# A change to a kernel

A Trainium2 kernel in raw Bass. Each change is traced through the code before it is run; then its result is given, and at the end why.

## The inputs

The reference program's inputs, by name, type and shape:

~~~text
x: float32 [2, 1024, 2048]
pos_BxS: int32 [2, 1024]
ctx_1024: float32 [2, 2048, 512]
g_xattn: float32 [1]
g_ffn: float32 [1]
L0_xattn_attn_read_w: float32 [512, 3, 4]
L0_xattn_attn_read_g: float32 [1536]
L0_xattn_attn_read_b: float32 [1536]
L0_xattn_qkv_w: float32 [3, 512, 512]
L0_xattn_attn_wod_w: float32 [520, 512]
L0_xattn_attn_wab_w: float32 [112, 512]
L0_xattn_attn_wab_b: float32 [112]
L0_xattn_attn_du_w: float32 [512, 8]
L0_xattn_attn_du_b: float32 [512]
L0_xattn_mlp_read_w: float32 [512, 2, 4]
L0_xattn_mlp_read_g: float32 [1024]
L0_xattn_mlp_read_b: float32 [1024]
L0_xattn_mlp_wod_w: float32 [520, 2048]
L0_xattn_mlp_wab_w: float32 [112, 2048]
L0_xattn_mlp_wab_b: float32 [112]
L0_xattn_mlp_du_w: float32 [512, 8]
L0_xattn_mlp_du_b: float32 [512]
L0_ffn_sign: float32 [2048, 2048]
L0_ffn_scale: float32 []
~~~

## The kernel

This version passes the check below. Parts that the changes do not touch are left out, as marked.

~~~python
from contextlib import ExitStack
import concourse.bass as bass
from concourse import mybir
F32 = mybir.dt.float32
F32R = mybir.dt.float32r
I32 = mybir.dt.int32
ALU = mybir.AluOpType
ACT = mybir.ActivationFunctionType
AX = mybir.AxisListType
P = 128
B, L = 2, 1024
H, C = 512, 4
D = H * C
NF = D // P
HC = H // P
NH, HD = 16, 32
# ... lines 17 to 20 left out
T = 512
NB = B * L // T
TT = T // P
KT = L // P
NA = (C - 1) * RH
ROWS = 128
HALF = ROWS // 2
WALL = H + ROWS
# ... lines 29 to 32 left out
class Count:
    def __init__(self, ctx, nc, name, per=1, unit=1, credit=0):
        self.sem = ctx.enter_context(nc.semaphore(name))
        self.per, self.unit, self.credit = per, unit, credit
    def at(self, i=0, k=1):
        assert not isinstance(k, int) or k * self.unit + self.credit > 0, "a wait's value stays positive"
        return i * (self.per * self.unit) + (k * self.unit + self.credit)
class Chain:
    def __init__(self, count):
        self.count, self.sem, self.step = count, count.sem, 0
# ... lines 43 to 52 left out
def setup_phase(nc, io, t):
    with ExitStack() as ctx:
        def ev(name, **k):
            return Count(ctx, nc, "s0_" + name, **k)
# ... lines 57 to 59 left out
        ang = ctx.enter_context(nc.sbuf_tensor("ang", [P, 2, B * KT, HD // 2], F32))
        turns = ctx.enter_context(nc.sbuf_tensor("turns", [P, 2, B * KT, HD // 2], F32))
# ... lines 62 to 65 left out
        loaded = ev("loaded", unit=16)
# ... lines 67 to 71 left out
        with nc.Block() as block:
# ... lines 73 to 77 left out
            def _(eng):
                for dst, src in loads:
                    eng.dma_start(dst, src).then_inc(loaded.sem, loaded.unit)
                eng.wait_ge(loaded.sem, loaded.at(k=len(loads)))
            @block.vector
            def _(eng):
# ... lines 84 to 90 left out
                eng.wait_ge(loaded.sem, loaded.at(k=len(loads)))
                eng.tensor_copy(pos_f[:], pos_i[:]).then_inc(dve_order.sem, 1)
                eng.wait_ge(dve_order.sem, dve_order.next(0))
                pb = pos_f[:].unsqueeze(2).to_broadcast([P, B * KT, HD // 2])
                ib = inv[:].unsqueeze(1).to_broadcast([P, B * KT, HD // 2])
# ... lines 96 to 140 left out
            def _(eng):
# ... lines 142 to 147 left out
                eng.wait_ge(loaded.sem, loaded.at(k=len(loads)))
# ... lines 149 to 158 left out
def read_phase(nc, io, t):
    with ExitStack() as ctx:
        def ev(name, **k):
            return Count(ctx, nc, "s1_" + name, **k)
# ... lines 163 to 169 stand in the diff
        ZH = [sb("ZH", [P, HC, T], F32R), nc.alloc_sbuf_tensor_at("ZH_last", [P, HC, T], F32R, offset=t["x_at"])]
        ZL = [sb("ZL", [P, HC, T], F32R), nc.alloc_sbuf_tensor_at("ZL_last", [P, HC, T], F32R, offset=t["x_at"] + 4 * HC * T)]
        R = sb("R", [P, 4, T])
        RT = sb("RT", [P, H])
        OUT = sb("OUT", [P, TT, H])
# ... lines 175 to 179 left out
        w_in, w_high, w_low = ev("w_in", per=4, unit=16), ev("w_high", per=3), ev("w_low", per=3)
        RAW = [SQY[:]] + [nc.alloc_sbuf_tensor_at(f"w_raw{o}", [P, HC, T], F32, offset=z_at + (o - 1) * 4 * HC * T)[:] for o in (1, 2)]
        def weights(k, o):
            return t[k][:, o * HC * H:(o + 1) * HC * H].rearrange("p (a n) -> p a n", a=HC)
        def z_place(n, s):
            return 1 if (n, s) == (NB - 1, 1) else 0
        xn_out = [ev(f"xn_out{a}", per=C, unit=16) for a in range(2)]
        xm, xv = ev("xm", per=2), ev("xv", per=HC + 1)
# ... lines 188 to 192 left out
        ys, z, zl = ev("ys", per=3), ev("z_and_high", per=6), ev("zl", per=3)
        X_COPIED, X_SQUARED, X_RSTD = (1, HC + 2), 2, HC + 3
        X_SCALED = HC
# ... lines 196 to 202 stand in the diff
        with nc.Block() as block:
            @block.gpsimd
            def _(eng):
                eng.wait_ge(w_in.sem, w_in.at(0, 4))
                for c in range(C):
                    eng.dma_start(*rows_of_x(t, io["x_c"], c, 1)).then_inc(x_in[1].sem, x_in[1].unit)
                for n in range(2, NB):
# ... lines 210 to 215 left out
            def _(eng):
                def store(n, s, tt):
                    if s:
                        eng.wait_ge(qk_ready.sem, qk_ready.at(n, (s - 1) * TT + tt + 1))
                    else:
                        eng.wait_ge(pjv_used.sem, pjv_used.at(n, tt + 1))
                    b, h = n // (L // T), n % (L // T)
                    eng.dma_start(io["qkv_s"][:, OUTPUT[s], b * (NH // 2):(b + 1) * (NH // 2), h * TT + tt:h * TT + tt + 1, :],
                                  OUT[:, tt].rearrange("p (h a d) -> p h a d", h=NH // 2, a=1)).then_inc(stored[tt].sem, stored[tt].unit)
                eng.wait_ge(x_in[0].sem, x_in[0].at(0, C))
                eng.dma_start(t["read1"][:], io["read1"]).then_inc(w_in.sem, w_in.unit)
                for o in range(3):
                    eng.dma_start(RAW[o], io["qkv"][:, o * HC * H:(o + 1) * HC * H].rearrange("p (a n) -> p a n", a=HC)).then_inc(w_in.sem, w_in.unit)
                for n in range(NB + 1):
                    for tt in range(TT if n else 0):
                        store(n - 1, 0, tt)
                    if n < NB:
                        eng.wait_ge(xn.sem, xn.at(n, X_SCALED + HC))
# ... lines 234 to 246 stand in the diff
                    for j in range(4):
                        mm = eng.matmul(ps[j * (P // 4):(j + 1) * (P // 4), bank], weights(j), tiles[:, j], start=start, stop=stop,
                                        skip_group_check=True)
# ... lines 250 to 252 left out
                def x_mean(n):
                    eng.wait_ge(x_in[n % 2].sem, x_in[n % 2].at(n // 2, C))
                    past(eng, x_act, n - 1, X_RSTD)
# ... lines 256 to 261 left out
                def x_var(n, g):
# ... lines 263 to 265 left out
                    quarters(XS, lambda j: t["ones_p"][:], SQX[g % 2], g == 0, g == HC - 1).then_inc(xv.sem, xv.unit)
                def x_var_close(n):
                    eng.wait_ge(x_act.sem, x_act.at(n, X_COPIED[1]))
                    close(XS, 0, xv)
                def read(n, s):
                    for hc in range(HC):
                        eng.wait_ge(xn.sem, xn.at(n, X_SCALED + hc + 1))
                        past(eng, y_in, n, s * HC + hc - 1)
                        if n + s + hc == 0:
                            eng.wait_ge(w_in.sem, w_in.at(0, 4))
                        quarters(RD[hc % 2], lambda j: t["read1"][:, 4 * hc + j, OUTPUT[s]], X[:, n % 2, 4 * hc:4 * hc + 4], True, True
                                 ).then_inc(rd.sem, rd.unit)
                def y_mean(n, s):
                    eng.wait_ge(y_in.sem, y_in.at(n, (s + 1) * HC))
                    past(eng, yc, n, s)
# ... lines 281 to 284 left out
                def y_var(n, s):
                    eng.wait_ge(y_act.sem, y_act.at(n, 3 * s + Y_SQUARED))
                    past(eng, y_act, n, 3 * s)
# ... lines 288 to 291 left out
                def project(n, s, first=0, last=TT):
# ... lines 293 to 298 left out
                    for tt in range(first, last):
                        k = s * TT + tt
                        bank = PJ[(n * 3 * TT + k) % NP]
                        before = (n * 3 * TT + k - NP) % (3 * TT)
                        m = n if k >= NP else n - 1
                        if before < TT:
                            past(eng, pjv_used, m, before + 1)
                        else:
                            past(eng, pjq_used, m, before - TT + 1)
                        step = 0
                        for ic in range(HC):
                            for zz, ww in ((ZH, "qkv_h"), (ZL, "qkv_h"), (ZH, "qkv_l")):
                                mm = eng.matmul(ps[:, bank], zz[place][:, ic, tt * P:(tt + 1) * P], t[ww][:, bass.ts(o * HC + ic, H)],
# ... lines 312 to 342 left out
                for n in range(1, NB + 1):
                    now, new = n < NB, n + 1 < NB
# ... lines 345 to 385 left out
            def _(eng):
# ... lines 387 to 393 left out
                def high(o):
                    eng.wait_ge(w_in.sem, w_in.at(0, 4))
                    eng.activation(weights("qkv_h", o), RAW[o], ACT.Copy).then_inc(w_high.sem, w_high.unit)
                def x_copy(n, k):
                    if k == 1:
                        eng.wait_ge(xm.sem, xm.at(n, 1))
                    else:
                        eng.wait_ge(xv.sem, xv.at(n, HC))
                    eng.activation(R[:, 0], ps[:, XS], ACT.Copy).then_inc(x_act.sem, x_act.unit)
                def x_square(n, g):
                    eng.wait_ge(xn.sem, xn.at(n, g + 1))
                    if g >= 2:
                        eng.wait_ge(xv.sem, xv.at(n, g - 1))
                    eng.activation(SQX[g % 2][:], X[:, n % 2, 4 * g:4 * g + 4], ACT.Square).then_inc(x_act.sem, x_act.unit)
                def x_rstd(n):
                    eng.wait_ge(xv.sem, xv.at(n, HC + 1))
# ... lines 410 to 436 left out
                def z_high(n, s):
# ... lines 438 to 440 left out
                    if z_place(n, s):
                        eng.wait_ge(xn_out[0].sem, xn_out[0].at(NB // 2 - 1, C))
                        eng.wait_ge(rd.sem, rd.at(NB - 2, 3 * HC))
# ... lines 444 to 446 left out
                def v_out(n, tt):
                    eng.wait_ge(pj.sem, pj.at(n, tt + 1))
                    past(eng, stored[tt], n - 1, 3)
                    eng.activation(OUT[:, tt], ps[:, PJ[(n * 3 * TT + tt) % NP]], ACT.Copy).then_inc(pjv_used.sem, pjv_used.unit)
# ... lines 451 to 541 left out
            def _(eng):
                def low(o):
# ... lines 544 to 566 left out
                def rope(n, s, tt):
                    k = s * TT + tt
                    eng.wait_ge(pj.sem, pj.at(n, k + 1))
                    src = ps[:, PJ[(n * 3 * TT + k) % NP]].rearrange("p (h d) -> p h d", h=NH)
                    tile = slice(n * TT + tt, n * TT + tt + 1)
                    cos = t["cos"][:, tile, :].to_broadcast([P, NH, HD])
                    sin = t["sin"][:, tile, :].to_broadcast([P, NH, HD])
                    a = OUT[:, tt].rearrange("p (h d) -> p h d", h=NH)
                    b = RT[:].rearrange("p (h d) -> p h d", h=NH)
                    hf = HD // 2
                    past(eng, qk_ready, n, k - TT)
                    eng.wait_ge(stored[tt].sem, stored[tt].at(n, s))
                    eng.tensor_tensor(a, src, cos, ALU.mult)
                    eng.tensor_tensor(b[:, :, 0:hf], src[:, :, hf:HD], sin[:, :, 0:hf], ALU.mult)
                    eng.tensor_tensor(b[:, :, hf:HD], src[:, :, 0:hf], sin[:, :, hf:HD], ALU.mult).then_inc(pjq_used.sem, pjq_used.unit)
                    eng.wait_ge(pjq_used.sem, pjq_used.at(n, k - TT + 1))
                    eng.tensor_tensor(OUT[:, tt], OUT[:, tt], RT[:], ALU.add).then_inc(qk_ready.sem, qk_ready.unit)
# ... lines 584 to 587 left out
                for o in range(3):
                    low(o)
# ... lines 590 to 599 left out
                for n in range(1, NB + 1):
                    now, new = n < NB, n + 1 < NB
# ... lines 602 to 626 left out
                    for tt in range(TT):
                        rope(n - 1, 2, tt)
# ... lines 629 to 631 left out
def attention_phase(nc, io, t):
    with ExitStack() as ctx:
        def ev(name, **k):
            return Count(ctx, nc, "s2_" + name, **k)
# ... lines 636 to 642 stand in the diff
        VO = [sb(f"v_ones{a}", [P, KT, 2, 2 * HD]) for a in range(2)]
        zeros = sb("zeros", [P, KT, 2, HD])
        MAXES = sb("maxes", [P, 2, KT, 2])
        NM = sb("neg_max", [P, 2, KT], F32R)
        NPT = 3
        PT = [sb(f"probs{a}", [P, 2, T]) for a in range(NPT)]
        RC = sb("recip", [P, 2, T])
        OT = [sb(f"heads_out{a}", [P, L]) for a in range(2)]
        ones = sb("ones_row", [STACK + 1, L])
        HF = NF // 2
        SIGN = [sb(f"sign_raw{a}", [P, HF, P]) for a in range(2)]
        SIGN_H, SIGN_L = ([sb(f"sign_{k}{a}", [P, HF, P], F32R) for a in range(2)] for k in ("high", "low"))
        APART, ONE, OTHER = sb("apart", [P, 2 * PAIRS]), sb("one", [P, 1]), sb("other", [P, 4])
        SIZE = sb("sign_low_size", [P, HF * P])
        WIDE = (2 * HC * P, WALL)
        WRAW = [sb(f"weight_raw{a}", [P, WIDE[a]]) for a in range(2)]
        WSPLIT = [sb(f"weight_split{a}", [P, 2, WIDE[a]], F32R) for a in range(2)]
        araw_at = (nc.sbuf_base + 31) // 32 * 32
        ARAW, ASPLIT = sb("wall_raw", [P, HC, WALL]), sb("wall_split", [P, HC, 2, WALL], F32R)
        ps = ctx.enter_context(nc.psum_tensor("ps2", [P, 8, 512], F32))
        TURN, MX, SC, O = (0, 1), (2, 3), 4, (6, 7)
        YH, YL = (nc.alloc_sbuf_tensor_at(f"y_first_{n}", [P, HC, T], F32R, offset=st_at + (6 * k + 2) * 4 * L) for k, n in enumerate(("high", "low")))
        YIN = ARAW[:, :, 0:T]
        ERAW = nc.alloc_sbuf_tensor_at("expand_raw", [ROWS, NX, P], F32, offset=araw_at)
# ... lines 667 to 669 left out
        MXP = [(e, q, a, min((q + 1) * P - a, T)) for e in range(2) for q in range(KT) for a in range(0, (q + 1) * P, T)]
        SCP = [(h, k, max(k * P, h * T), (h + 1) * T - max(k * P, h * T))
               for h in range(L // T) for k in range((h + 1) * TT)]
        NMX, NSC = len(MXP), len(SCP)
        HMX = NMX // 2
        last_of = [max(p for p, x in enumerate(SCP) if x[0] == h) + 1 for h in range(L // T)]
        loaded = [ev(f"loaded_{n}", unit=16) for n in "qkv"]
        high, low, v_in = ev("high", per=4), ev("low", per=2), ev("v_in")
# ... lines 678 to 684 left out
        stored = [ev(f"stored{a}", per=2, unit=16) for a in range(2)]
# ... lines 686 to 696 left out
        def past(eng, count, i, k=1):
            if i * count.per + k > 0:
                eng.wait_ge(count.sem, count.at(i, k) if k > 0 else count.at(0, i * count.per + k))
# ... lines 700 to 702 left out
        def front(n):
            return 0 <= n < PAIRS
        with nc.Block() as block:
            @block.sync
            def _(eng):
                def load(o, n):
                    eng.dma_start(G[o][:], io["qkv_s"][:, o, n:n + 1]).then_inc(loaded[o].sem, loaded[o].unit)
# ... lines 710 to 722 left out
                def store_heads(n):
                    eng.wait_ge(o_out.sem, o_out.at(n, 4))
                    for e in range(2):
                        eng.dma_start(io["y_s"][n * 2 + e:n * 2 + e + 1].rearrange("a d t -> (a d) t"), OT[n % 2][64 * e:64 * e + HD]
                                      ).then_inc(stored[n % 2].sem, stored[n % 2].unit)
                def load_operands(n):
                    eng.wait_ge(high.sem, high.at(n - 1, 4))
# ... lines 730 to 737 stand in the diff
                load_operands(1)
                eng.wait_ge(ones_in.sem, ones_in.at(k=2))
                for a in range(3):
# ... lines 741 to 744 left out
                for n in range(PAIRS + 1):
                    if front(n + 1):
                        eng.wait_ge(v_in.sem, v_in.at(n))
                        load(2, n + 1)
                    if n >= 2:
                        store_heads(n - 2)
                    if n == PAIRS - 4:
                        for a in range(2):
                            eng.wait_ge(stored[a].sem, stored[a].at(PAIRS // 4 - 1, 2))
                        eng.wait_ge(wall_expand_y_cut.sem, wall_expand_y_cut.at(k=4))
                        eng.dma_start(YIN, io["y_v"][:, 0:HC, 0:T]).then_inc(const_y_in.sem, const_y_in.unit)
                    if front(n):
# ... lines 757 to 762 stand in the diff
                        store_weights(1, n)
                        if n == 1:
                            eng.wait_ge(wall_expand_y_cut.sem, wall_expand_y_cut.at(k=2))
# ... lines 766 to 769 left out
                store_heads(PAIRS - 1)
                eng.wait_ge(wall_out.sem, wall_out.at())
                eng.wait_ge(const_y_in.sem, const_y_in.at(k=len(consts) + 2))
                for a in range(2):
                    eng.wait_ge(stored[a].sem, stored[a].at(PAIRS // 2 - 1, 2))
                    eng.wait_ge(sign_out[a].sem, sign_out[a].at(PAIRS - 1, 2))
                    eng.wait_ge(weight_out[a].sem, weight_out[a].at(PAIRS - 1))
            @block.gpsimd
            def _(eng):
                for a in range(2):
                    eng.memset(VO[a][:], 1.0)
                eng.memset(zeros[:], 0.0)
                eng.memset(MAXES[:], -3e38)
# ... lines 783 to 789 stand in the diff
                    eng.wait_ge(sign_in[e].sem, sign_in[e].at(n))
                    past(eng, sign_out[e], n - 1, 2)
                    eng.tensor_tensor(SIGN_H[e][:], SIGN[e][:], ONE[:].unsqueeze(2).to_broadcast([P, HF, P]), ALU.mult).then_inc(probed.sem, probed.unit)
                    eng.wait_ge(probed.sem, probed.at(n, 2 * e + 1))
                    past(eng, judged, n - 1, e + 1)
                    eng.tensor_tensor(SIGN_L[e][:], SIGN[e][:], SIGN_H[e][:].bitcast(F32), ALU.subtract).then_inc(probed.sem, probed.unit)
                def cut_weights(n, e):
                    eng.wait_ge(weight_in[e].sem, weight_in[e].at(n))
                    past(eng, weight_out[e], n - 1)
# ... lines 799 to 801 left out
                for n in range(PAIRS):
                    take_v(n)
                    if n == 2:
                        eng.wait_ge(const_y_in.sem, const_y_in.at(k=len(consts) + 1))
                        eng.tensor_tensor(t["expand"][:], ERAW[:], ONE[:].unsqueeze(2).to_broadcast([ROWS, NX, P]), ALU.mult).then_inc(wall_expand_y_cut.sem, wall_expand_y_cut.unit)
# ... lines 807 to 810 left out
                    if n == PAIRS - 1:
                        eng.wait_ge(const_y_in.sem, const_y_in.at(k=len(consts) + 2))
                        eng.wait_ge(sc.sem, sc.at(n - 2, 2 * NSC))
                        eng.tensor_tensor(YH[:], YIN, ONE[:].unsqueeze(2).to_broadcast([P, HC, T]), ALU.mult).then_inc(wall_expand_y_cut.sem, wall_expand_y_cut.unit)
                        eng.wait_ge(wall_expand_y_cut.sem, wall_expand_y_cut.at(k=5))
                        eng.tensor_tensor(YL[:], YIN, YH[:].bitcast(F32), ALU.subtract).then_inc(wall_expand_y_cut.sem, wall_expand_y_cut.unit)
                    for e in range(2):
# ... lines 818 to 823 stand in the diff
                        eng.tensor_tensor(ASPLIT[:, :, 1], ARAW[:], ASPLIT[:, :, 0].bitcast(F32), ALU.subtract).then_inc(wall_expand_y_cut.sem, wall_expand_y_cut.unit)
            @block.tensor
            def _(eng):
                def turn(n, j):
                    e, which, half = j // 4, j // 2 % 2, j % 2
                    if j in (0, 2):
                        eng.wait_ge(high.sem, high.at(n, j + 2))
                        eng.wait_ge(low.sem, low.at(n, j // 2 + 1))
                    if j == 0:
                        past(eng, (row_dve, row_act)[half], n - 1, 1)
                    elif j == 1:
                        past(eng, (row_dve, row_act)[half], n - 1, 1)
                    elif j < 6:
                        past(eng, (tr_dve, tr_act)[half], n, j // 2)
                    else:
                        past(eng, (tr_dve, tr_act)[half], n, 3)
                        past(eng, (row_dve, row_act)[half], n - 1, 2)
                    for tt in range(TT):
                        mm = eng.transpose(ps[0:STACK, TURN[half], tt * P:(tt + 1) * P].bitcast(F32R),
                                           S[which][:, half * TT + tt, e], t["ident_r"][:])
                    mm.then_inc(tr.sem, tr.unit)
                def maxima(n, m):
# ... lines 846 to 849 left out
                    past(eng, mx_read, n, m - 1)
# ... lines 851 to 858 left out
                def rows(n, e):
                    eng.wait_ge(nm.sem, nm.at(n, e + 1))
                    for half in range(2):
                        if e == 0:
                            past(eng, (tr_dve, tr_act)[half], n, 4)
                        elif front(n + 1):
                            past(eng, (tr_dve, tr_act)[half], n + 1, 3)
                        else:
                            past(eng, (row_dve, row_act)[half], n, 1)
                        for c in range(TT):
                            mm = eng.matmul(ps[0:1, TURN[half], c * P:(c + 1) * P], NM[:, e, half * TT + c:half * TT + c + 1], t["ident_r"][:],
                                            start=True, stop=True, skip_group_check=True)
                        mm.then_inc(row.sem, row.unit)
                def score(v, p, e):
# ... lines 873 to 878 left out
                    past(eng, ex, v, 2 * (p - 1) + e + 1)
# ... lines 880 to 886 left out
                def weigh(v, p):
# ... lines 888 to 890 left out
                    if k == 0:
                        past(eng, o_out, v - 1, 4 if h else 2)
                    c = q0 - h * T
                    for e in range(2):
                        eng.wait_ge(ex.sem, ex.at(v, 2 * p + e + 1))
                        mm = eng.matmul(ps[64 * e:64 * e + 2 * HD, O[h], c:c + w], VO[v % 2][:, k, e], PT[p % NPT][:, e, 0:w],
                                        start=k == 0, stop=p + 1 == last_of[h], skip_group_check=True)
                    mm.then_inc(pv.sem, pv.unit)
                def wall_sum(g):
                    eng.wait_ge(wall_expand_y_cut.sem, wall_expand_y_cut.at(k=6))
                    for e in (row_dve, row_act):
                        eng.wait_ge(e.sem, e.at(PAIRS - 1, 2))
                    eng.wait_ge(mx_read.sem, mx_read.at(PAIRS - 1, NMX))
                    if g == HC:
                        eng.wait_ge(wall_read_other.sem, wall_read_other.at(k=1))
                    rows = slice(g * P, (g + 1) * P) if g < HC else slice(H, WALL)
                    out = ps[0:P if g < HC else ROWS, WALL_BANK[g], 0:T]
# ... lines 908 to 916 left out
                for n in range(PAIRS + 1):
                    m = 0
                    for p in range(NSC):
# ... lines 920 to 931 left out
                        if n == PAIRS and p in WALL_AT:
# ... lines 933 to 938 left out
                weigh(PAIRS - 1, NSC - 1)
                eng.wait_ge(wall_read_other.sem, wall_read_other.at(k=HC + 3))
                eng.matmul(ps[:, 0, 0:1], t["ones_h"][:], OTHER[:, 0:1], start=True, stop=True).then_inc(wall_summed.sem, wall_summed.unit)
# ... lines 942 to 948 stand in the diff
                                       ).then_inc(high.sem, high.unit)
                def out(n, j):
                    e, which = j // 4, j // 2 % 2
# ... lines 952 to 956 left out
                def exp(v, p, e):
                    h, k, q0, w = SCP[p]
                    eng.wait_ge(sc.sem, sc.at(v, 2 * p + e + 1))
                    past(eng, pv, v, p + 1 - NPT)
                    eng.activation(PT[p % NPT][:, e, 0:w], ps[:, SC + e, 0:w], ACT.Exp, scale=HD ** -0.5).then_inc(ex.sem, ex.unit)
                def recip(v, h, e):
                    eng.wait_ge(pv.sem, pv.at(v, last_of[h]))
                    past(eng, o_out, v - 1, 2 * h + e + 1)
                    d = slice(64 * e, 64 * e + HD)
                    eng.activation(RC[d, h], ps[64 * e + HD:64 * e + 2 * HD, O[h]], ACT.Ln).then_inc(o_ln.sem, o_ln.unit)
                    eng.wait_ge(o_ln.sem, o_ln.at(v, 2 * h + e + 1))
                    eng.activation(RC[d, h], RC[d, h], ACT.Exp, scale=-1.0).then_inc(o_part.sem, o_part.unit)
                def judge(n, e):
                    eng.wait_ge(probed.sem, probed.at(n, 2 * e + 2))
                    past(eng, judged, n, e)
                    eng.activation(SIZE[:], SIGN_L[e][:].rearrange("p f o -> p (f o)").bitcast(F32), ACT.Abs,
                                   accum_out=APART[:, n * 2 + e:n * 2 + e + 1]).then_inc(judged.sem, judged.unit)
                def small_highs():
                    eng.wait_ge(wall_summed.sem, wall_summed.at(k=HC + 1))
                    eng.wait_ge(const_y_in.sem, const_y_in.at(k=len(consts) + 2))
                    for k, tile in enumerate(t["small_1"]):
# ... lines 978 to 985 left out
                for n in range(PAIRS + 1):
                    for p in range(NSC):
# ... lines 988 to 996 left out
                        if n == PAIRS and p - 1 in WALL_AT and WALL_AT[p - 1] == HC:
# ... lines 998 to 1006 left out
                for e in range(2):
                    recip(PAIRS - 1, 1, e)
            @block.vector
            def _(eng):
                eng.memset(ones[:], 1.0).then_inc(ones_in.sem, ones_in.unit)
                eng.wait_ge(ones_in.sem, ones_in.at(k=2))
                def take_low(n, o):
                    eng.wait_ge(high.sem, high.at(n, 2 * o + 2))
                    place = (2, 1)[o]
                    eng.tensor_tensor(S[o][:, :, :, place * HD:(place + 1) * HD], G[o][:].rearrange("p k (e d) -> p k e d", e=2),
                                      S[o][:, :, :, 0:HD].bitcast(F32), ALU.subtract).then_inc(low.sem, low.unit)
# ... lines 1018 to 1031 left out
                def head_out(v, h, e):
                    if h == 0 and e == 0:
                        past(eng, stored[v % 2], v // 2 - 1, 2)
                    eng.wait_ge(o_part.sem, o_part.at(v, 2 * h + e + 1))
                    d = slice(64 * e, 64 * e + HD)
                    eng.tensor_tensor(OT[v % 2][d, h * T:(h + 1) * T], ps[d, O[h]], RC[d, h], ALU.mult).then_inc(o_out.sem, o_out.unit)
                def wall_out(g):
# ... lines 1039 to 1041 left out
                    else:
                        eng.wait_ge(const_y_in.sem, const_y_in.at(k=len(consts) + 2))
                        eng.wait_ge(small_high.sem, small_high.at())
                        for k, tile in enumerate(t["small_1"]):
# ... lines 1046 to 1052 left out
                for n in range(PAIRS + 1):
                    m = 0
                    for p in range(NSC):
# ... lines 1056 to 1072 left out
                        if n == PAIRS and p - 1 in WALL_AT:
                            wall_out(WALL_AT[p - 1])
                for e in range(2):
                    head_out(PAIRS - 1, 1, e)
# ... lines 1077 to 1082 left out
                eng.wait_ge(judged.sem, judged.at(PAIRS - 1, 2))
# ... lines 1084 to 1088 left out
def block_phase(nc, io, t):
    with ExitStack() as ctx:
        def ev(name, **k):
            return Count(ctx, nc, "s3_" + name, **k)
        def sb(name, shape, dt=F32):
            return ctx.enter_context(nc.sbuf_tensor(name, shape, dt))
        KB = 1024
        EX, RW, GB, BIAS, DUB = (t[n] for n in ("expand", "read2", "read2_gb", "bias", "du_b"))
        RES = [sb(f"product_scaled{a}", [P, T]) for a in range(2)]
        R2 = [sb("rstd_gate", [P, T])] * (NB - 1) + [sb("rstd_gate_last", [P, T])]
        UW = 2 * HC * P
        def arena(name, kb):
# ... lines 1101 to 1117 stand in the diff
        YL, YH = ([in_u(f"y_{n}", 16 + 8 * k, [P, HC, T], F32R)] * NB for k, n in enumerate(("low", "high")))
        YL[1], YH[1] = (in_x(f"y_{n}_1", 8 * k, [P, HC, T], F32R) for k, n in enumerate(("low", "high")))
        Y = [in_u("Y2", 16, [P, 2, HC, T])] * NB
# ... lines 1121 to 1127 stand in the diff
            return HID_0 if v == 0 else HID_1 if v == 1 else HID
        H_COUNT, h_made = {}, [0, 0, 0]
        for v in range(NB):
            for c in range(C):
# ... lines 1132 to 1134 left out
            H_COUNT[v] = list(h_made)
        NQ = 4
        FQ = NF // NQ
        SH, SL = ([in_s(f"sign_{n}{q}", 8 * k + 2 * q, [P, FQ, P], F32R) for q in range(NQ)] for k, n in enumerate("hl"))
# ... lines 1139 to 1147 stand in the diff
            tiles["SK"] = small(f"SK_{name}", skip_at, [P, T])
# ... lines 1149 to 1155 stand in the diff
        NE = HC + 2 * C - 1
        def sign_bank(m):
            return F0 if m == 0 else (F0, SMALL)[(m - 1) % 2]
        TURNS = [(0, 0), (1, 0), (0, 1), (2, 0), (1, 1), (3, 0), (2, 1), (3, 1)]
# ... lines 1160 to 1162 left out
        y_in, w_in = ev("y_in", unit=16), ev("w_in", unit=16)
# ... lines 1164 to 1196 left out
            def at(self, place):
                while self.done < len(self.places) and self.places[self.done] <= place:
                    next(self.steps)
                    self.done += 1
# ... lines 1201 to 1203 left out
        with nc.Block() as block:
            @block.sync
            def _(eng):
                def load_weights(v, m):
                    a = m % 2
                    eng.wait_ge(up.sem, up.at(0, v * NM + m - 1))
                    eng.dma_start(U[a][:].bitcast(F32), io["up_s"][m]).then_inc(up_in[a].sem, up_in[a].unit)
                    eng.wait_ge(acc.sem, acc.at(0, v * NM + m - 1))
                    eng.dma_start(W[a][:].bitcast(F32), io["proj_s"][m]).then_inc(proj_in[a].sem, proj_in[a].unit)
# ... lines 1213 to 1221 left out
                for v in range(NB):
# ... lines 1223 to 1229 left out
                eng.wait_ge(w_in.sem, w_in.at(LAST - 1))
# ... lines 1231 to 1233 left out
            def _(eng):
                def program(with_low):
# ... lines 1236 to 1300 left out
                    def load_walls(v):
# ... lines 1302 to 1304 left out
                        eng.dma_start(WA[:].bitcast(F32), io["wall_s"]).then_inc(w_in.sem, w_in.unit)
                    def low(u, m):
# ... lines 1307 to 1397 left out
            def _(eng):
# ... lines 1399 to 1418 left out
                def walls(v):
                    for e in (yh, yl):
                        eng.wait_ge(e.sem, e.at(v))
                    eng.wait_ge(w_in.sem, w_in.at(0, max(v, 1)))
# ... lines 1423 to 1591 left out
            def _(eng):
# ... lines 1593 to 1603 left out
                def write(s, w, tiles, banks):
                    E0, E1, SP, RG, SK = (tiles[n] for n in ("E0", "E1", "SP", "RG", "SK"))
# ... lines 1606 to 1622 left out
                    eng.activation(SK[:], ps[:, banks[n % len(banks)]], ACT.Copy).then_inc(sk.sem, sk.unit)
# ... lines 1624 to 1661 left out
                def first_write(v):
# ... lines 1663 to 1669 left out
                    if v != 1:
                        eng.wait_ge(wr.sem, wr.at(s, 4))
                        eng.dma_start(U[0][:].bitcast(F32), io["up_s"][0]).then_inc(up_in[0].sem, up_in[0].unit)
                        eng.dma_start(W[0][:].bitcast(F32), io["proj_s"][0]).then_inc(proj_in[0].sem, proj_in[0].unit)
                        eng.wait_ge(h_out[2].sem, h_out[2].at(0, H_COUNT[v, 2]))
                        eng.wait_ge(y.sem, y.at(v, 3))
                        eng.dma_start(U[1][:].bitcast(F32), io["up_s"][1]).then_inc(up_in[1].sem, up_in[1].unit)
                        eng.dma_start(W[1][:].bitcast(F32), io["proj_s"][1]).then_inc(proj_in[1].sem, proj_in[1].unit)
# ... lines 1678 to 1696 left out
                def second_write(u):
# ... lines 1698 to 1712 left out
                    for g in range(4):
# ... lines 1714 to 1719 left out
                        eng.activation(SQ[u][g % 2][:], X2[u][:, d], ACT.Square).then_inc(sq2.sem, sq2.unit)
# ... lines 1721 to 1763 left out
            def _(eng):
# ... lines 1765 to 1806 left out
                def channel(s, c, h, o, tiles):
                    E, OG, DL, SK = [tiles["E0"], tiles["E1"]], tiles["OG"], tiles["DL"], tiles["SK"]
# ... lines 1809 to 1891 left out
                def second_write(u):
# ... lines 1893 to 1901 left out
                    yield from factors(s, 1, mlp[u], (X0, X1) if u == LAST else (F0,))
                    eng.wait_ge(o_1.sem, o_1.at(u))
                    for c in range(C):
                        h = X2[u][:, c * HC:(c + 1) * HC]
                        eng.wait_ge(h_back.sem, h_back.at(u, C))
                        yield from channel(s, c, h, O1[:], mlp[u])
                        piece = XP[u][c % 2]
# ... lines 1909 to 1966 left out
                for u in range(LAST):
                    inner(u + 1, Between(second_write(u), IN_INNER))
                    if u + 2 < NB:
# ... lines 1970 to 1972 left out
def build(nc, args):
    io = dict(args)
    io["x"] = args["x"].rearrange("f p t -> p f t")
    io["qkv_s"] = nc.dram_tensor("qkv_scratch", [P, 3, B * NH // 2, KT, 2 * HD], F32, kind="Internal").ap()
    io["y_s"] = nc.dram_tensor("y_scratch", [B * NH, HD, L], F32, kind="Internal").ap()
    io["y_v"] = io["y_s"].rearrange("(n q) d t -> (q d) n t", q=P // HD)
    io["out"] = args["out"].rearrange("f p t -> p f t")
    io["h_s"] = nc.dram_tensor("h_scratch", [NB, P, C, HC, T], F32, kind="Internal").ap()
    xn = nc.dram_tensor("xn_scratch", [NF, P, B * L], F32, kind="Internal").ap()
    io["xn"] = xn.rearrange("f p t -> p f t")
    for name, rows in (("x_c", args["x"]), ("xn_c", xn)):
        io[name] = [rows[c * HC:(c + 1) * HC].rearrange("a (j h) t -> h (a j) t", j=C) for c in range(C)]
    for name, shape in (("up_s", [NM, P, 2, 2 * HC * P]), ("proj_s", [NM, P, 2, WALL]), ("wall_s", [P, HC, 2, WALL]),
                        ("sign_h", [NF, P, NF, P]), ("sign_l", [NF, P, NF, P])):
        io[name] = nc.dram_tensor(name + "_scratch", shape, F32, kind="Internal").ap()
    with ExitStack() as ctx:
        def sb(name, shape, dt=F32):
            return ctx.enter_context(nc.sbuf_tensor(name, shape, dt))
        t = {
            "ones_d": sb("ones_d", [P, P]), "ones_h": sb("ones_h", [P, P]), "ones_p": sb("ones_p", [P, P // 4]), "ones_q": sb("ones_q", [P, P // 4]), "eps": sb("eps", [P, 1]),
            "ident_r": sb("ident_r", [P, P], F32R),
            "gate": sb("gate", [P, 2]), "sign_other": sb("sign_other", [P, 1], I32),
        }
        with ExitStack() as mid:
# ... lines 1997 to 2002 stand in the diff
                t["cos"] = sbf("cos", [P, B * KT, HD])
                t["sin"] = sbf("sin", [P, B * KT, HD])
                t["read1"] = sbf("read1", [P, NF, 3, P // C])
# ... lines 2006 to 2008 left out
                t["x_at"] = (nc.sbuf_base + 31) // 32 * 32
                t["X"] = sbf("X", [P, 2, NF, T])
                t["x_in"] = [Count(first, nc, f"x_in{half}", per=C, unit=16) for half in range(2)]
                setup_phase(nc, io, t)
                read_phase(nc, io, t)
            for name, shape in (("out_1", [P, HC, T]), ("read2", [P, HC, 2, C]),
                                ("read2_gb", [P, 2, 2, HC]), ("bias", [ROWS, 2]), ("du_b", [P, 2, HC])):
                t[name] = sbm(name + "_sb", shape)
            t["expand"] = sbm("expand_sb", [ROWS, NX, P], F32R)
            t["small_1"] = [sbm(f"small_1{k}", [ROWS, T], F32R) for k in "ab"]
            attention_phase(nc, io, t)
            block_phase(nc, io, t)
def layouts(x, pos_BxS, ctx_1024, g_xattn, g_ffn, L0_xattn_attn_read_w, L0_xattn_attn_read_g,
# ... lines 2022 to 2036 left out
    def small(w):
        a, bb, sk = w[:NA], w[NA:2 * NA], w[2 * NA:]
        order = [q.reshape(RH, C - 1, *q.shape[1:]).swapaxes(0, 1).reshape(NA, *q.shape[1:]) for q in (a, bb)]
        return np.concatenate([*order, sk])
    def wall(wod, wab):
        w = np.concatenate([wod[:H], spread(np.concatenate([wod[H:], small(wab)]))]).T
        return w.reshape(-1, P, WALL)
# ... lines 2044 to 2046 left out
    def expand(du_a, du_m):
# ... lines 2048 to 2054 left out
        low = np.roll(e, HALF, axis=0)
        low[HALF + P // 4:HALF + P // 4 + DR] = 0.0
        return e + low
# ... lines 2058 to 2062 left out
    return {
        "x": x.reshape(B * L, HC, P, C).transpose(3, 1, 2, 0).reshape(NF, P, B * L),
        "pos": pos_BxS.reshape(B * KT, P).T,
        "inv_freq": np.broadcast_to((1.0 / 10000.0 ** (np.arange(HD // 2, dtype=np.float32) / np.float32(HD // 2))
                                     ).astype(np.float32), (P, HD // 2)),
# ... lines 2068 to 2075 left out
        "qkv": L0_xattn_qkv_w.reshape(3, H, HC, P).transpose(3, 0, 2, 1).reshape(P, 3 * HC * H),
# ... lines 2077 to 2084 left out
def kernel(**inputs):
# ... lines 2086 to 2090 left out
    args = {k[3:]: nc.dram_tensor(k, v.shape, mybir.dt.from_np(v.dtype), kind="ExternalInput").ap()
            for k, v in arrays.items()}
    args["out"] = nc.dram_tensor("out", [NF, P, B * L], F32, kind="ExternalOutput").ap()
    build(nc, args)
    result = run_bass_kernel_spmd(nc, [arrays], core_ids=[0]).results[0]["out"]
    return result.reshape(C, HC, P, B, L).transpose(3, 4, 1, 2, 0).reshape(B, L, D)
~~~

## The check

Each version is built for the chip and then run in the instruction-level simulator with its race detector on. The run must end, and the outputs must be finite and agree with the reference within bounds. A version can fail by a data race, a semaphore race, a deadlock, NaN or inf, wrong values, a read of memory that it has not written, or a refusal by the build. The simulator fills memory that was never written with NaN and refuses most reads of bytes that still belong to an earlier tile. The race detector takes semaphore waits and drains, with what follows from them, as order. Queue order serves between TensorE's matmuls and transposes, except in the row-tile case below; on another engine it does not order a compute instruction's write after an earlier compute instruction's read, whatever the distance. It also counts as data races, when nothing orders them, two engines on one PSUM bank and 32-partition quadrant, reads included; two matmuls from different row tiles of one tiling mode into one bank and quadrant; and two Pool instructions in which different Q7 cores both read or both write the same 16 partitions, the cores being counted from each operand's start partition. A wait on an engine's compute instruction covers its earlier compute instructions. Most reads of SBUF or PSUM bytes last written under another tensor's name are refused, padding included.

## Change 1, to the kernel above

~~~diff
--- before.py
+++ after.py
@@ -163,7 +163,8 @@
         def sb(name, shape, dt=F32):
             return ctx.enter_context(nc.sbuf_tensor(name, shape, dt))
         X = t["X"]
-        SQX = [sb(f"SQX{a}", [P, HC, T]) for a in range(2)]
+        SQX = [sb("SQX0", [P, HC, T]), nc.alloc_sbuf_tensor_at("SQX1", [P, HC, T], F32, offset=t["early_at"])]
+        EARLY = [nc.alloc_sbuf_tensor_at(f"first_{n}", [P, KT, 2 * HD], F32, offset=t["early_at"] + 8 * KT * HD * k) for k, n in enumerate("qkv")]
         SQY = sb("SQY", [P, HC, T])
         Y = sb("Y", [P, 3, HC, T])
         z_at = (nc.sbuf_base + 31) // 32 * 32
@@ -196,7 +197,7 @@
         Y_SQUARED, Y_COPIED, Y_RSTD = 1, 2, 3
         Z, Z_HIGH = 1, 2
         pj, pjv_used, pjq_used, qk_ready = ev("pj", per=3 * TT), ev("pjv_used", per=TT), ev("pjq_used", per=2 * TT), ev("qk_ready", per=2 * TT)
-        stored = [ev(f"stored{tt}", per=3, unit=16) for tt in range(TT)]
+        stored = t["qkv_stored"]
         def past(eng, count, i, k=1):
             if i * count.per + k > 0:
                 eng.wait_ge(count.sem, count.at(0, i * count.per + k))
@@ -234,13 +235,18 @@
                         for c in range(C):
                             src, dst = rows_of_x(t, io["xn_c"], c, n)
                             eng.dma_start(dst, src).then_inc(xn_out[n % 2].sem, xn_out[n % 2].unit)
+                    if n == NB:
+                        eng.wait_ge(xv.sem, xv.at(NB - 1, HC + 1))
+                        for tt in range(TT):
+                            eng.wait_ge(stored[tt].sem, stored[tt].at(L // T - 1, 3))
+                        for o in range(3):
+                            eng.dma_start(EARLY[o][:], io["qkv_s"][:, o, 0:1]).then_inc(w_in.sem, w_in.unit)
                     for s in (1, 2):
                         for tt in range(TT if n else 0):
                             store(n - 1, s, tt)
+                eng.wait_ge(w_in.sem, w_in.at(0, 7))
                 for half in range(2):
                     eng.wait_ge(xn_out[half].sem, xn_out[half].at(NB // 2 - 1, C))
-                for tt in range(TT):
-                    eng.wait_ge(stored[tt].sem, stored[tt].at(NB - 1, 3))
             @block.tensor
             def _(eng):
                 def quarters(bank, weights, tiles, start, stop):
@@ -636,7 +642,7 @@
         def sb(name, shape, dt=F32):
             return ctx.enter_context(nc.sbuf_tensor(name, shape, dt))
         PAIRS = B * NH // 2
-        G = [sb(f"G{n}", [P, KT, 2 * HD]) for n in "qkv"]
+        G = [nc.alloc_sbuf_tensor_at(f"G{n}", [P, KT, 2 * HD], F32, offset=t["early_at"] + 8 * KT * HD * k) for k, n in enumerate("qkv")]
         S = [sb(f"stack_{n}", [P, KT, 2, STACK], F32R) for n in "qk"]
         st_at = (nc.sbuf_base + 31) // 32 * 32
         ST = [[[sb(f"turned_{n}{a}{e}", [STACK + 1, L], F32R) for e in range(2)] for a in range(3)] for n in "qk"]
@@ -730,8 +736,6 @@
                     eng.wait_ge(low.sem, low.at(n - 1, 2))
                     for o in range(2):
                         load(o, n)
-                for o in range(3):
-                    load(o, 0)
                 for e in range(2):
                     load_weights(e, 0)
                 eng.dma_start(ARAW[:], io["wall_a"]).then_inc(wall_in.sem, wall_in.unit)
@@ -757,6 +761,9 @@
                         store_weights(0, n)
                         if front(n + 1):
                             load_weights(0, n + 1)
+                    if n + 2 == PAIRS // 2:
+                        for tt in range(TT):
+                            eng.wait_ge(t["qkv_stored"][tt].sem, t["qkv_stored"][tt].at(NB - 1, 3))
                     if front(n + 2):
                         load_operands(n + 2)
                     if front(n):
@@ -783,7 +790,7 @@
                 eng.memset(ONE[:], 1.0).then_inc(ones_in.sem, ones_in.unit)
                 eng.wait_ge(ones_in.sem, ones_in.at(k=2))
                 def take_v(n):
-                    eng.wait_ge(loaded[2].sem, loaded[2].at(n))
+                    past(eng, loaded[2], n - 1)
                     past(eng, pv, n - 2, NSC)
                     eng.tensor_tensor(VO[n % 2][:, :, :, 0:HD], G[2][:].rearrange("p k (e d) -> p k e d", e=2), zeros[:], ALU.add).then_inc(v_in.sem, v_in.unit)
                 def probe(n, e):
@@ -818,6 +825,7 @@
                         probe(n, e)
                         cut_weights(n, e)
                     if n == 0:
+                        eng.wait_ge(low.sem, low.at(1, 2))
                         eng.wait_ge(wall_in.sem, wall_in.at())
                         eng.tensor_tensor(ASPLIT[:, :, 0], ARAW[:], ONE[:].unsqueeze(2).to_broadcast([P, HC, WALL]), ALU.mult).then_inc(wall_expand_y_cut.sem, wall_expand_y_cut.unit)
                         eng.wait_ge(wall_expand_y_cut.sem, wall_expand_y_cut.at(k=1))
@@ -942,7 +950,7 @@
             @block.scalar
             def _(eng):
                 def take_high(n, o):
-                    eng.wait_ge(loaded[o].sem, loaded[o].at(n))
+                    past(eng, loaded[o], n - 1)
                     past(eng, tr, n - 1, 8)
                     for j in ((0, 1), (0, 2))[o]:
                         eng.activation(S[o][:, :, :, j * HD:(j + 1) * HD], G[o][:].rearrange("p k (e d) -> p k e d", e=2), ACT.Copy
@@ -1101,17 +1109,19 @@
             base = (nc.sbuf_base + 31) // 32 * 32
             sb(name, [P, kb * KB // 4])
             return lambda n, at, shape, dt=F32: nc.alloc_sbuf_tensor_at(n, shape, dt, offset=base + int(at * KB))
+        def in_e(n, shape, dt=F32):
+            return nc.alloc_sbuf_tensor_at(n, shape, dt, offset=t["early_at"])
         in_x, in_b, in_z, in_u, in_v, in_s = (arena("place_" + n, kb) for n, kb in
-                                                    (("x", 32), ("b", 52), ("z", 32), ("u", 32), ("v", 13), ("s", 16)))
+                                                    (("x", 32), ("b", 52), ("z", 32), ("u", 32), ("v", 5), ("s", 16)))
         LAST = NB - 1
         ZH, ZL = in_z("ZH2", 0, [P, 2, HC, T], F32R), in_z("ZL2", 16, [P, 2, HC, T], F32R)
-        U = [in_u("up0", 0, [P, 2, UW], F32R), in_v("up1", 0, [P, 2, UW], F32R)]
-        W = [in_u("proj0", 8, [P, 2, WALL], F32R), in_v("proj1", 8, [P, 2, WALL], F32R)]
+        U = [in_u("up0", 0, [P, 2, UW], F32R), in_e("up1", [P, 2, UW], F32R)]
+        W = [in_u("proj0", 8, [P, 2, WALL], F32R), in_v("proj1", 0, [P, 2, WALL], F32R)]
         SG, PR = in_u("silu", 16, [P, T]), in_u("product", 18, [P, T])
         MH, ML = ([in_u(f"inner_{n}{a}", 20 + 2 * (2 * k + a), [P, T], F32R) for a in range(2)] for k, n in enumerate("hl"))
         O1, SM1 = t["out_1"], t["small_1"]
         WA = in_b("wall_a", 32, [P, HC, 2, WALL], F32R)
-        HID = [in_b("hidden0", 32, [P, HC, T]), in_b("hidden1", 40, [P, HC, T]), in_v("hidden2", 0, [P, HC, T])]
+        HID = [in_b("hidden0", 32, [P, HC, T]), in_b("hidden1", 40, [P, HC, T]), in_e("hidden2", [P, HC, T])]
         HID_0 = [in_s("hidden0_0", 0, [P, HC, T]), in_x("hidden1_0", 24, [P, HC, T]), HID[2]]
         HID_1 = [in_s("hidden0_1", 0, [P, HC, T]), in_s("hidden1_1", 8, [P, HC, T])]
         YIN = in_s("y_raw", 8, [P, HC, T])
@@ -1121,7 +1131,7 @@
         Y[1] = in_x("Y2_1", 0, [P, 2, HC, T])
         R = [in_b("rstd_read", 48, [P, 2, T])] * NB
         R[1] = in_x("rstd_read_1", 28, [P, 2, T])
-        SM0 = [[in_u("small_0a", 14, [ROWS, T], F32R), in_v("small_0b", 8, [ROWS, T], F32R)]] * NB
+        SM0 = [[in_u("small_0a", 14, [ROWS, T], F32R), in_v("small_0b", 0, [ROWS, T], F32R)]] * NB
         SM0[0], SM0[1] = SM1, SM1
         O0 = [O1, in_x("out_1_1", 16, [P, HC, T])]
         def pieces(v):
@@ -1139,9 +1149,9 @@
         X2 = [in_x("x2", 0, [P, NF, T])] * LAST + [in_z("x2_last", 0, [P, NF, T])]
         XL = [in_x("XL", 0, [P, NF, T], F32R)] * LAST + [in_z("XL_last", 0, [P, NF, T], F32R)]
         XH = [in_b("XH", 0, [P, NF, T], F32R)] * LAST + [in_u("XH_last", 0, [P, NF, T], F32R)]
-        XP = [[in_s(f"x_piece{a}", 8 * a, [P, HC, T]) for a in range(2)]] * LAST + [[in_v("x_piece_last0", 0, [P, HC, T]), in_b("x_piece_last1", 32, [P, HC, T])]]
+        XP = [[in_s(f"x_piece{a}", 8 * a, [P, HC, T]) for a in range(2)]] * LAST + [[in_e("x_piece_last0", [P, HC, T]), in_b("x_piece_last1", 32, [P, HC, T])]]
         SQ = [[in_b(f"sq{a}", 32 + 8 * a, [P, HC, T]) for a in range(2)]] * LAST
-        SQ.append([in_b("sq_last0", 32, [P, HC, T]), in_v("sq_last1", 0, [P, HC, T])])
+        SQ.append([in_b("sq_last0", 32, [P, HC, T]), in_e("sq_last1", [P, HC, T])])
         def work(name, big, small, at, sat, skip_at):
             tiles = {n: big(f"{n}_{name}", at + 8 * k, [P, HC, T]) for k, n in enumerate(("E0", "E1", "OG", "DL"))}
             tiles["SP"], tiles["RG"] = (small(f"{n}_{name}", sat + 6 * k, [P, 3, T]) for k, n in enumerate(("SP", "RG")))
@@ -1149,7 +1159,7 @@
             return tiles
         attn = work("attn", in_z, in_u, 0, 0, 12)
         mlp = [work("mlp", in_b, in_b, 0, 32, 44)] * LAST + [work("mlp_last", in_u, in_b, 0, 40, 0)]
-        mlp[LAST]["SK"] = in_v("SK_last", 8, [P, T])
+        mlp[LAST]["SK"] = in_v("SK_last", 0, [P, T])
         first = [attn, mlp[0], attn, attn]
         ps = ctx.enter_context(nc.psum_tensor("ps3", [P, 8, 512], F32))
         SMALL, X0, X1, F0 = 4, 5, 6, 7
@@ -1997,6 +2007,9 @@
             def sbm(name, shape, dt=F32):
                 return mid.enter_context(nc.sbuf_tensor(name, shape, dt))
             t["masks_r"] = sbm("masks_r", [P, 2, P], F32R)
+            t["early_at"] = (nc.sbuf_base + 31) // 32 * 32
+            sbm("early", [P, HC, T])
+            t["qkv_stored"] = [Count(mid, nc, f"qkv_stored{tt}", per=3, unit=16) for tt in range(TT)]
             with ExitStack() as first:
                 def sbf(name, shape, dt=F32):
                     return first.enter_context(nc.sbuf_tensor(name, shape, dt))
~~~

### Trace

1. Hunks in diff order.
- Read phase: `SQX[1]` moves to `t["early_at"]`. `EARLY`, named `first_q`, `first_k` and `first_v`, is laid over the same bytes.
- `stored` becomes `t["qkv_stored"]`, owned by `mid`.
- At `n == NB` the sync queue waits on `xv` and `stored`, then loads pair 0 into `EARLY`, counting on `w_in`. The end of the block waits for `w_in` 7 and no longer for `stored`.
- Attention: `G`, named `Gq`, `Gk` and `Gv`, becomes three placed tensors at `early_at`. `load(o, 0)` is removed.
- A `stored` wait is added at `n + 2 == PAIRS // 2`.
- `take_v` and `take_high` wait for `loaded` through `past(..., n - 1)`.
- Pool gains a wait on `low.at(1, 2)` before `ASPLIT`.
- Block phase: `up1`, `hidden2`, `x_piece_last0` and `sq_last1` move to `early_at`. Arena `v` shrinks from 13 to 5 KiB, and its remaining tenants move to offset 0.
- Build: `early` of `[P, HC, T]` and the four counters are added to `mid`.

2. Sizes at `early_at`. `early` is 4·512·4 = 8192 bytes per partition. `SQX1` is the same. Each `EARLY` is `KT`·64·4 = 8·64·4 = 2048 bytes, and the step `8 * KT * HD * k` is 2048k, so q, k and v fill bytes 0 to 6143. `G` uses the same three offsets and shape. Addresses agree exactly and stay inside the reserve.

3. Can the early loads overwrite a live `SQX1`? It is written by `x_square` for g = 1 and 3 and read by `x_var`. The queue first does `eng.wait_ge(xv.sem, xv.at(NB - 1, HC + 1))`, which covers the last group's `x_var` and the closing matmul of block 3. A wait on a TensorE matmul's increment covers that engine's earlier matmuls, and the `ACT` writes precede the matmuls that read them. That line closes it.

4. Is pair 0 in `qkv_s` complete when it is loaded? Pair 0 belongs to batch 0, so its tiles come from blocks 0 and 1. The wait is `stored[tt].at(1, 3)` = 1·48 + 48 = 96, six stores per `tt`. Stores on one `tt` do not overlap: `rope` waits `stored[tt].at(n, s)` before it rewrites `OUT[:, tt]`, and `v_out` waits for the previous block's third store. So 96 cannot be made of a later store's partial increments, and the DMA's read follows its producers.

5. `w_in` counts. The four first loads give 64; the three early ones bring 112, and `w_in.at(0, 7)` = 112 wants all seven. Can an early increment meet a wait for 64? `read` on TensorE has waited for 64 before its matmuls, and the early loads follow `xv` of block 3. Pool's wait for 64 precedes the `x_in[1]` loads, which TensorE needs before `xv` of block 1. The three `high(o)` calls on ScalarE wait for 64 as well; the line that calls them is left out.

6. `loaded` in attention. `past(eng, loaded[o], n - 1)` has i·1 + 1 = n. At n = 0 there is no wait; at n = 1 it is `at(0)` = 16, the first `load(o, 1)`; at n = 15 it is 240, the fifteenth load. The counts match the removed trio. Time order for n = 0 rests on sync's wait for 112 at the end of the read block, before the attention block begins. The printed counts close without a deadlock.

7. Who writes `G` before its first read? Under the names `Gq`, `Gk` and `Gv` the only writer printed is `eng.dma_start(G[o][:], io["qkv_s"][:, o, n:n + 1])`. The diff removes `for o in range(3): load(o, 0)`. What remains is `load_operands(1)`, whose first line is `eng.wait_ge(high.sem, high.at(n - 1, 4))`, i.e. after all four high copies of pair 0, and `load(2, n + 1)` after `v_in.at(n)`, i.e. after `take_v(0)`. So no `G` tensor can have been written when pair 0 is taken.

8. What does pair 0 read, then? `take_high(0, 0)` runs `eng.activation(S[o]..., G[o][:]..., ACT.Copy)`. Those bytes were last written through `EARLY[0][:]`, the distinct tensor `first_q`, made by a separate `alloc_sbuf_tensor_at`. The check refuses most reads of bytes last written under another tensor's name. Nothing in the attention phase rewrites them as `Gq` first. `take_v(0)` reads `Gv` over `first_v`, and `take_low(0, o)` reads both operands, in the same way. The values would be right by address, but the ownership rule is broken on every schedule. Everything else printed in SBUF that crosses a phase goes through one tensor object in `t`, such as `masks_r` or `cos`; here only the address is carried in `t["early_at"]`.

9. The dropped final `stored` wait. `load_operands(8)` is issued at n = 6, right after the new wait for `stored` at (3, 3) = 192, and `load(2, 8)` comes at n = 7, so batch 1's data in DRAM is ordered. The last `s = 2` stores may still be reading `OUT` when attention begins, since issue order on a queue is not completion. Does attention write those bytes before n = 6? `OUT` sits late in the read phase, and `ASPLIT` late in attention. The sums are close, but `NX` and lines 2006 to 2008 are left out, so the overlap cannot be settled. `low.at(1, 2)` follows from pair 1's loads, which carry no `stored` order; the Trainium skill's DMA page says DMAs from one issuing engine do not complete first in, first out. A race here is possible, not shown.

10. Could the wait on `low.at(1, 2)` hang Pool? `low` of pair 1 needs `high` of pair 1, which needs loads issued after pair 0's `high` and `low`, and `tr` of pair 0. Before this wait Pool has already done `take_v(0)`, the probes and the weight cuts of n = 0. No printed producer of `low(1, 2)` needs `ASPLIT`; part of the loops is left out.

11. Block phase. `up1` is 2·1024·4 = 8 KiB, and `hidden2`, `x_piece_last0` and `sq_last1` are 8 KiB each, the same sharing as in arena `v` bytes 0 to 8191. `proj1` is 2·640·4 = 5120 bytes, exactly 5 KiB; `small_0b` and `SK_last` are 2 KiB. The moves keep their relative overlaps, and the two places total 13 KiB as before. The last reader of `G` is in attention, a phase earlier. Nothing is found here.

12. Weighing. The certain fault is step 8: ScalarE's, VectorE's and Pool's first reads of `G` for pair 0 touch bytes owned by `first_q`, `first_k` and `first_v`, with no write under the `G` names before them. The possible `OUT` overlap of step 9 ranks below it, and falls later, since Pool's `ASPLIT` write follows pair 1's `low`. The forecast is a refused read of another tensor's data at the start of attention.

Verdict before the run: it reads memory that it has not written, or goes out of bounds (chance of passing: 7 in 100).

### Result

The version read memory that it had not written, or went out of bounds.

~~~text
RuntimeError: Attempt to read data for sbuf tensor Gq_2553 (id: 56) accessed memory that's potentially conflicting with
  - first_q_156 (line 167, 
~~~

## Trying a fix

Step 8 found this fault. The message names `Gq`, the first of attention's three `G` tensors, against `first_q`, which is `EARLY[0]` at the same `t["early_at"]`; the text is cut after line 167. A repair must give both phases the same tensor objects, for k and v too.

~~~diff
--- before.py
+++ after.py
@@ -165,5 +165,5 @@
         X = t["X"]
         SQX = [sb("SQX0", [P, HC, T]), nc.alloc_sbuf_tensor_at("SQX1", [P, HC, T], F32, offset=t["early_at"])]
-        EARLY = [nc.alloc_sbuf_tensor_at(f"first_{n}", [P, KT, 2 * HD], F32, offset=t["early_at"] + 8 * KT * HD * k) for k, n in enumerate("qkv")]
+        EARLY = t["qkv_early"] = [nc.alloc_sbuf_tensor_at(f"G{n}", [P, KT, 2 * HD], F32, offset=t["early_at"] + 8 * KT * HD * k) for k, n in enumerate("qkv")]
         SQY = sb("SQY", [P, HC, T])
         Y = sb("Y", [P, 3, HC, T])
@@ -643,5 +643,5 @@
             return ctx.enter_context(nc.sbuf_tensor(name, shape, dt))
         PAIRS = B * NH // 2
-        G = [nc.alloc_sbuf_tensor_at(f"G{n}", [P, KT, 2 * HD], F32, offset=t["early_at"] + 8 * KT * HD * k) for k, n in enumerate("qkv")]
+        G = t["qkv_early"]
         S = [sb(f"stack_{n}", [P, KT, 2, STACK], F32R) for n in "qk"]
         st_at = (nc.sbuf_base + 31) // 32 * 32
~~~

Pair 0 is then written and read through one object per operand, and the wait for `w_in` 7 orders the two. Addresses, counts and space stay as they were. The risk is a fault hidden so far: the last stores may still read `OUT` while `ASPLIT` is written. The wait on `low.at(1, 2)` follows later loads on the same rings, whose writes come after those reads, so that order likely holds unless an earlier write reaches `OUT`. Chance of passing: 80 in 100.

The patched version passed the check.

The run confirms that one tensor object per operand lifts the refusal, and shows no second fault; the patched version was not run on a chip. The program does the same as before, so only the check is quieted. Nothing of the change is given up. "A repair must give both phases the same tensor objects" is too strong: a write through `G` before its first read would serve too, as the removed `load(o, 0)` did. The forecast's `OUT` placement rests on left-out lines.

## Why change 1 failed

The check's own rule decides: most reads of SBUF or PSUM bytes last written under another tensor's name are refused, and ScalarE's copy from `Gq` is such a read. Before the change `load(o, 0)` wrote pair 0 through `G` inside attention, so writer and readers shared one object.

Only the checker objects to this fault. Both names cover the same bytes with the same shape and dtype, and sync waits for `w_in` at 112; the Trainium skill's page on DMA says that the full increment means the data has landed. Neither version was run on a chip.

The trace in hindsight. Steps 7 and 8 decided it, and both hold.

Step 9's doubt over `OUT` rested partly on left-out lines, and the failing result does not settle it. The patched version keeps the same `stored` and `low` waits, and the check found no race or hang there. What can order it is the ring rule: within one queue of one DMA engine a later packet's write comes after an earlier packet's read. Pair 1's loads follow the last stores on sync's queue, and Pool's wait on `low.at(1, 2)` follows those loads. Step 9 missed this order: it argued only from `stored` and from the order in which DMAs complete. That covers the stores' reads of `OUT` where load and store packets share rings; their placement on engines is not printed, so the chip side stays open.

To carry over. When a load is moved into an earlier phase and its destination is placed by address, check that the last write before each read goes through the reader's own tensor object: share one object, or write through the reader's object first. Under this check an equal address and shape are not enough.
